# A change to a kernel

A Trainium2 kernel in raw Bass. Each change is traced through the code before it is run; then its result is given, and at the end why.

## The inputs

The reference program's inputs, by name, type and shape:

~~~text
L0_attn_x: float32 [16, 256, 128]
L0_attn_W: float32 [128, 512]
L0_attn_b: float32 [512]
L0_attn_input_bias: float32 [128]
L0_attn_scale: float32 [128]
L0_ffn_rW1: float32 [64, 128]
L0_ffn_rb1: float32 [64]
L0_ffn_ln_g: float32 [64]
L0_ffn_ln_b: float32 [64]
L0_ffn_rW2: float32 [8, 64]
L0_ffn_rb2: float32 [8]
L0_ffn_qW: float32 [8, 128, 128]
L0_ffn_qb: float32 [8, 128]
L0_ffn_kW: float32 [8, 128, 128]
L0_ffn_kb: float32 [8, 128]
L0_ffn_vW: float32 [8, 128, 128]
L0_ffn_vb: float32 [8, 128]
L0_ffn_oW: float32 [8, 128, 128]
L0_ffn_ob: float32 [8, 128]
~~~

## The kernel

This version passes the check below. Parts that the changes do not touch are left out, as marked.

~~~python
import concourse.bass as bass
from concourse import mybir
from contextlib import ExitStack
fp32 = mybir.dt.float32
bf16 = mybir.dt.bfloat16
u32 = mybir.dt.uint32
ALU = mybir.AluOpType
ACT = mybir.ActivationFunctionType
AX = mybir.AxisListType
B, T, D = 16, 256, 128
TILES = B * T // 128
NE, H, DH = 8, 16, 8
R = D // 2
PAIRS = H // 2
UNITS = 2 * PAIRS
CAP = 10.0
SCALE = float(DH) ** -0.5
# ... lines 18 to 23 stand in the diff
    with ctx:
        def sb(name, shape, dt=fp32):
            return ctx.enter_context(nc.sbuf_tensor(name, shape, dt))
# ... lines 27 to 30 left out
        w_gates = sb("w_gates", [128, 4 * D])
# ... lines 32 to 35 left out
        scale_bc = sb("scale_bc", [128, D])
# ... lines 37 to 39 left out
        lng_bc = sb("lng_bc", [128, R])
        lnb_bc = sb("lnb_bc", [128, R])
# ... lines 42 to 45 left out
        o_w = sb("o_w", [128, PAIRS * D])
        q_b = sb("q_b", [128, PAIRS])
        k_b = sb("k_b", [128, PAIRS])
        v_b = sb("v_b", [128, H * NE * DH])
        ob_w = sb("ob_w", [128, D])
# ... lines 51 to 64 stand in the diff
        e_f = sb("e_f", [128, T])
        th_i = sb("th_i", [128, T])
# ... lines 67 to 75 left out
        rdn = sb("rdn", [128, T])
        hid = sb("hid", [128, T])
# ... lines 78 to 95 stand in the diff
        hr_T = sb("hr_T", [128, 128])
        lg = sb("lg", [128, 2 * NE])
# ... lines 98 to 109 left out
        k_m = [sb(f"k_m{i}", [128, T]) for i in range(2)]
# ... lines 111 to 119 left out
        ps_tt = ps("ps_t", [128, 1024])
        ps_t = [ps_tt[:, i * 512:(i + 1) * 512] for i in range(2)]
        ps_mv = ps("ps_mv", [128, 1024])
        ps_m, ps_v = ps_mv[:, 0:512], ps_mv[:, 512:1024]
        small_m = ps_m[:, 0:T]
        def row_halves(tab, n=2):
# ... lines 126 to 136 stand in the diff
        s = {n: sem(n) for n in names}
        block = ctx.enter_context(nc.Block())
        def seq(tab, g, per):
            return tab[:, bass.ds(g * per, per)]
        def bc(ap, n):
            return ap.rearrange("p (a o) -> p a o", o=1).to_broadcast([ap.shape[0], ap.shape[1], n])
        def tile2(ap):
            return ap.rearrange("p (a b) -> p a b", a=2)
        def over_tiles(ap):
            return ap.rearrange("p (o r) -> p o r", o=1).to_broadcast([128, 2, ap.shape[1]])
        def exists(n):
            return not isinstance(n, int) or 0 <= n <= LAST
        @block.sync
        def _(sp):
# ... lines 151 to 164 left out
            sp.dma_start(q_w[:, :], qW).then_inc(s["w_in"], 16)
            sp.dma_start(k_w[:, :], kW).then_inc(s["w_in"], 16)
            sp.dma_start(v_w[:, :], vW).then_inc(s["w_in"], 16)
            sp.dma_start(v_b[:, :], vb.to_broadcast([128, H * NE * DH])).then_inc(s["w_in"], 16)
            sp.dma_start(o_w[:, :], oW).then_inc(s["w_in"], 16)
            sp.dma_start(xs[:, 6 * D:16 * D].rearrange("p (a d) -> p a d", a=10), xv[:, 6:16, :]).then_inc(s["x_in"], 16)
            sp.dma_start(xs[:, 16 * D:].rearrange("p (a d) -> p a d", a=TILES - 16), xv[:, 16:, :]).then_inc(s["x_in"], 16)
            yv = out.rearrange("b (h p) d -> p (b h) d", p=128)
            with sp.Fori(0, B) as b:
                sp.wait_ge(s["y_ready"], b + 1)
                sp.dma_start(yv[:, bass.ds(2 * b, 2), :], tile2(seq(xs, b, 2 * D))).then_inc(s["y_out"], 16)
            sp.wait_ge(s["y_out"], 16 * B)
        @block.gpsimd
        def _(pool):
            pool.memset(ident[:, :], 0.0).then_inc(s["zero"], 1)
# ... lines 180 to 193 stand in the diff
                pool.tensor_tensor(e_z[:, :], e_i[:, :], g_z[:, :], ALU.mult).then_inc(s["ez_ready"], 1)
            def tokens_in(q):
                pool.tensor_copy(x_cur[:, :], x_hT[:, :]).then_inc(s["xcur_ready"], 1)
            def scaled(n, p, r):
# ... lines 198 to 200 left out
                for h in range(2):
                    pr = tile2(prob[u][:, h * 512:(h + 1) * 512])
                    pool.tensor_tensor(pr, pr, bc(fac[:, u * 4 + 2 * h:u * 4 + 2 * h + 2], T),
                                       ALU.mult).then_inc(s["scaled_ready"], 1)
            def summed(n, p, b):
                pool.wait_ge(s["om_ready"], n + 1)
                if p == 0:
                    if not (isinstance(b, int) and b == 0):
                        pool.wait_ge(s["out_ps"], b)
                    pool.wait_ge(s["gT_ready"], b + 1)
                pool.tensor_tensor(o_sum[:, p * T:(p + 1) * T], o_m[:, 0:T], o_m[:, T:2 * T],
                                   ALU.add).then_inc(s["osum_ready"], 1)
                if p == 0:
                    pool.tensor_copy(g_cur[:, :], g_T[:, :]).then_inc(s["gcur_ready"], 1)
# ... lines 215 to 225 stand in the diff
                if exists(n - 5):
                    summed(n - 5, (p - 5) % PAIRS, b if p >= 5 else b - 1)
# ... lines 228 to 251 stand in the diff
                for p in range(PAIRS):
                    cycle(b, p, b + 1, b + 2, b + 3)
# ... lines 254 to 266 left out
        def _(act):
# ... lines 268 to 275 left out
            act.wait_ge(s["b_ready"], 3)
            def normed_t(q, bank=None):
                act.wait_ge(s["xn_ps"], q + 1)
                dst = row_halves(x_nT) if bank is None else x_nT[:, :]
                src = from_halves() if bank is None else bank[:, 0:T]
                act.activation(dst, src, ACT.Copy).then_inc(s["xnT_ready"], 1)
            def forget_input(q):
                act.wait_ge(s["fi_ps"], q + 1)
                act.activation(e_f[:, :], ps_m[:, 0:T], ACT.Exp, bias=b_gates[:, 1:2])
                act.activation(th_i[:, :], ps_m[:, T:2 * T], ACT.Tanh, bias=b_ti[:, 0:1],
                               scale=1.0 / CAP).then_inc(s["th_ready"], 1)
            def input_exp(q):
                act.wait_ge(s["th_ready"], q + 1)
                act.activation(e_i[:, :], th_i[:, :], ACT.Exp, scale=CAP).then_inc(s["ei_ready"], 1)
            def output_z(q, bank=ps_m):
# ... lines 291 to 302 stand in the diff
                src = from_halves() if bank is None else bank[:, 0:T]
                act.activation(dst, src, ACT.Copy).then_inc(s["xhT_ready"], 1)
            def router_hidden_t(q, bank=None):
                act.wait_ge(s["hrT_ps"], q + 1)
                dst = row_halves(hr_T, 1) if bank is None else hr_T[:, :]
                src = from_halves(1) if bank is None else bank[:, 0:128]
                act.activation(dst, src, ACT.Relu).then_inc(s["hrT_ready"], 1)
# ... lines 310 to 312 left out
            def choices_t(q, bank=None):
                def dst(tab):
                    return row_halves(tab) if bank is None else tab[:, :]
                src = from_halves() if bank is None else bank[:, 0:T]
# ... lines 317 to 321 left out
            def k_evac(n, p):
                act.wait_ge(s["q_ready"], n + 1)
                act.activation(k_m[p % 2][:, :], ps_m[:, T:2 * T], ACT.Identity, bias=k_b[:, p:p + 1],
                               scale=SCALE).then_inc(s["k_ready"], 1)
# ... lines 326 to 332 left out
            def to_sbuf(n, p, r):
                act.wait_ge(s["pT_ps"], 2 * n + r + 1)
                dst = probT[2 * (p % 2) + r][:, :].rearrange("p (i o q) -> p o i q", o=2, q=64)
                act.activation(dst, ps_tt[:, :].rearrange("p (o i q) -> p o i q", o=2, q=64),
                               ACT.Copy).then_inc(s["pT_ready"], 1)
            def cycle(b, p, q2, q1, q0):
                n = PAIRS * b + p
                if exists(n - 3):
                    to_sbuf(n - 3, (p - 3) % PAIRS, 0)
# ... lines 342 to 348 stand in the diff
                if q2 is not None and p == 4:
# ... lines 350 to 372 stand in the diff
            output_z(0, ps_s[0])
            normed_t(1, ps_v)
            act.wait_ge(s["sf_ready"], 4)
            forget_input(1)
# ... lines 377 to 381 left out
            hidden_tokens(0, ps_s[1])
            act.wait_ge(s["w_small"], 16 * NSMALL)
            act.mul(k_b[:, :], k_b[:, :], SCALE).then_inc(s["kb_ready"], 1)
# ... lines 385 to 387 left out
            act.wait_ge(s["kb_ready"], 1)
            act.wait_ge(s["qk_ps"], 1)
# ... lines 390 to 396 stand in the diff
                for p in range(PAIRS):
                    cycle(b, p, b + 1, b + 2, b + 3)
# ... lines 399 to 408 left out
        def _(dve):
            dve.memset(rw2[:, :], 0.0).then_inc(s["tail_zero"], 1)
            dve.memset(ob_w[:, :], 0.0).then_inc(s["tail_zero"], 1)
            dve.wait_ge(s["ident_ready"], 1)
            for r in range(2):
# ... lines 414 to 432 stand in the diff
                    dve.tensor_scalar(x_n[:, j * D:(j + 1) * D], x_tiles(q)[j], mv1[:, 2 * j:2 * j + 1],
# ... lines 434 to 446 stand in the diff
                dve.tensor_tensor_scan(run_m[:, :], s_f[:, :], e_i[:, :], 1.0, ALU.mult, ALU.max).then_inc(s["m_ready"], 1)
                dve.tensor_tensor_scan(run_n[:, :], s_f[:, :], e_i[:, :], 0.0, ALU.mult, ALU.add).then_inc(s["n_ready"], 1)
            def stabilized(q):
                dve.wait_ge(s["m_ready"], q + 1)
                dve.wait_ge(s["n_ready"], q + 1)
                dve.scalar_tensor_tensor(run_n[:, :], run_m[:, :], 1e-6, run_n[:, :], ALU.mult, ALU.add).then_inc(s["nm_ready"], 1)
            def denominators(q):
                dve.wait_ge(s["oz_ready"], q + 1)
                dve.wait_ge(s["nm_ready"], q + 1)
                dve.scalar_tensor_tensor(dn[:, :], g_o[:, :], 1.0, run_n[:, :], ALU.add, ALU.mult).then_inc(s["dn_ready"], 1)
            def denominator_chunk(q, k):
                if k == 0:
                    dve.wait_ge(s["dn_ready"], q + 1)
                dve.reciprocal(rdn[:, k * 64:(k + 1) * 64], dn[:, k * 64:(k + 1) * 64]).then_inc(s["rdn_ready"], 1)
            def scan_c(q):
                dve.wait_ge(s["ez_ready"], q + 1)
                dve.tensor_tensor_scan(run_c[:, :], s_f[:, :], e_z[:, :], 0.0, ALU.mult, ALU.add).then_inc(s["c_ready"], 1)
            def hidden(q):
# ... lines 465 to 485 stand in the diff
                    dve.tensor_scalar(x_n2[:, j * D:(j + 1) * D], x_tiles(q)[j], mv2[:, 2 * j:2 * j + 1],
                                      rs2[:, j:j + 1], ALU.subtract, ALU.mult).then_inc(s["xn2_ready"], 1)
            def router_hidden(q, bank=small_m):
                dve.wait_ge(s["hr_ps"], q + 1)
                dve.tensor_tensor(tile2(hr[:, :]), tile2(bank[:, 0:2 * R]), over_tiles(rb1_bc[:, :]),
# ... lines 491 to 498 stand in the diff
            def router_normed(q):
                dve.wait_ge(s["hrg_ready"], 2 * q + 2)
                dve.wait_ge(s["rs3_ready"], q + 1)
                for j in range(2):
                    dve.scalar_tensor_tensor(hr_b[:, j * R:(j + 1) * R], hr_g[:, j * R:(j + 1) * R], rs3[:, j:j + 1],
                                             lnb_bc[:, :], ALU.mult, ALU.add).then_inc(s["hrb_ready"], 1)
            def logits(q):
                dve.wait_ge(s["lg_ps"], q + 1)
                dve.tensor_tensor(tile2(lg[:, :]), tile2(ps_m[:, 0:2 * NE]), over_tiles(rb2_bc[:, :]),
                                  ALU.add).then_inc(s["lg_ready"], 1)
# ... lines 509 to 532 left out
            def gates(q):
# ... lines 534 to 540 left out
                for r in range(2):
                    step(dve.tensor_tensor(tile2(g_e[:, r * 2 * NE:(r + 1) * 2 * NE]),
                                           tile2(goh[:, :])[:, :, r * NE:(r + 1) * NE], bc(g[r], NE), ALU.mult), q)
                assert steps[0] == TOP_STEPS
                dve.tensor_tensor(tile2(goh[:, :])[:, :, 2 * NE:3 * NE], tile2(g_e[:, 0:2 * NE]), tile2(g_e[:, 2 * NE:4 * NE]),
                                  ALU.add).then_inc(s["goh_ready"], 1)
            def masks(q, bank=ps_m):
                dve.wait_ge(s["mask_ps"], q + 1)
                dve.tensor_scalar(seq(mask, q, 2 * T), bank[:, :], 1.0, None, ALU.mult).then_inc(s["mask_ready"], 1)
            def q_evac(n, p, b, bank=ps_m):
                if p == 0:
                    dve.wait_ge(s["mask_ready"], b + 1)
                dve.wait_ge(s["qk_ps"], n + 1)
# ... lines 554 to 559 stand in the diff
                                  over_tiles(v_b[:, p * 128:(p + 1) * 128]), ALU.add).then_inc(s["v_ready"], 1)
            def maxes(n, p, r, heads=(0, 1)):
# ... lines 562 to 568 left out
            def factors(n, p, b):
# ... lines 570 to 576 left out
                dve.tensor_tensor(f4, f4, g4, ALU.mult).then_inc(s["fac_ready"], 1)
            def masked(n, b):
                dve.wait_ge(s["pv_ps"], n + 1)
                if not (isinstance(n, int) and n == 0):
                    dve.wait_ge(s["osum_ready"], n)
                dve.tensor_tensor(o_m[:, :], ps_v[:, :], seq(mask, b, 2 * T), ALU.mult).then_inc(s["om_ready"], 1)
            def finished(b):
                dve.wait_ge(s["out_ps"], b + 1)
                dve.tensor_tensor(seq(xs, b, 2 * D), ps_m[:, 0:2 * D], seq(xs, b, 2 * D), ALU.add).then_inc(s["y_ready"], 1)
            def cycle(b, p, q2, q1, q0):
# ... lines 587 to 652 stand in the diff
            dve.wait_ge(s["xn_ps"], 1)
# ... lines 654 to 661 stand in the diff
            for k in range(4):
# ... lines 663 to 672 stand in the diff
            normed_mid(0)
            scans(1)
            stabilized(1)
            router_hidden(0, ps_v)
# ... lines 677 to 680 left out
            denominator_chunk(1, 0)
            denominator_chunk(1, 1)
# ... lines 683 to 716 left out
        def _(pe):
            pe.wait_ge(s["ident_ready"], 1)
            pe.wait_ge(s["w_first"], 16 * 3)
            HALVES = (0, 64)
            def product(dst, left, right, start=True, stop=True):
                for o in HALVES:
                    last = pe.matmul(dst[o:o + 64, :], left[:, o:o + 64], right, start=start, stop=stop,
                                     skip_group_check=not (start and stop))
                return last
            def transpose2(bank, src, done):
                for j in range(2):
                    last = product(bank[:, j * 128:(j + 1) * 128], src[:, j * 128:(j + 1) * 128], ident[:, :])
                last.then_inc(s[done], 1)
            def transpose_rows(src, done, n=2):
                for j in range(n):
                    for o in HALVES:
# ... lines 733 to 740 stand in the diff
                elif q2 is not None and p == 4:
# ... lines 742 to 753 stand in the diff
                if q2 is not None and p == 4:
# ... lines 755 to 760 stand in the diff
            def forget_input(q):
                pe.wait_ge(s["xnT_ready"], q + 1)
                product(ps_m[:, 0:T], w_gates[:, D:2 * D], x_nT[:, :])
                product(ps_m[:, T:2 * T], w_gates[:, 0:D], x_nT[:, :]).then_inc(s["fi_ps"], 1)
            def output_z(q, bank=ps_m):
                product(bank[:, 0:T], w_gates[:, 2 * D:3 * D], x_nT[:, :])
                product(bank[:, T:2 * T], w_gates[:, 3 * D:4 * D], x_nT[:, :]).then_inc(s["oz_ps"], 1)
            def hidden_t(q, bank=ps_m):
                pe.wait_ge(s["h_ready"], q + 1)
                transpose2(bank, hid, "h_ps")
            def routed_t(q, bank=small_m):
                pe.wait_ge(s["xn2_ready"], 2 * q + 2)
                transpose2(bank, x_n2, "xn2_ps")
            def router_hidden(q, bank=small_m):
                pe.wait_ge(s["xhT_ready"], q + 1)
                for j in range(2):
                    last = product(bank[:, j * R:(j + 1) * R], x_hT[:, j * 128:(j + 1) * 128], rw1[:, :])
                last.then_inc(s["hr_ps"], 1)
# ... lines 779 to 781 left out
            def logits(q):
                pe.wait_ge(s["hrT_ready"], q + 1)
                product(ps_m[:, 0:2 * NE], hr_T[:, :], rw2[:, :]).then_inc(s["lg_ps"], 1)
# ... lines 785 to 787 left out
            def masks(q, bank=ps_m):
# ... lines 789 to 792 left out
            def qk_proj(p, bank=ps_m):
                product(bank[:, 0:T], q_w[:, p * 128:(p + 1) * 128], x_cur[:, :])
                product(bank[:, T:2 * T], k_w[:, p * 128:(p + 1) * 128], x_cur[:, :]).then_inc(s["qk_ps"], 1)
            def v_proj(p, bank=ps_v):
                for c in range(2):
# ... lines 798 to 811 stand in the diff
                            last = pe.matmul(ps_s[r][:, h * 512 + j * T:h * 512 + (j + 1) * T],
                                             q_m[p % 2][64 * h:64 * h + 64, r * T + j * 128:r * T + (j + 1) * 128],
                                             k_m[p % 2][64 * h:64 * h + 64, :], start=True, stop=True)
                    last.then_inc(s["scores_ready"], 1)
            def keys_wait(n, r):
                pe.wait_ge(s["scaled_ready"], 4 * n + 2 * r + 2)
                if r == 1 or exists(n - 1):
# ... lines 819 to 845 left out
            def project_pairs(b, pairs):
                pe.wait_ge(s["osum_ready"], PAIRS * b + pairs[-1] + 1)
                for p in pairs:
                    for half in range(2):
                        last = product(ps_m[:, half * 128:(half + 1) * 128],
                                       o_sum[:, p * T + half * 128:p * T + (half + 1) * 128],
                                       o_w[:, p * D:(p + 1) * D], start=False, stop=(p == PAIRS - 1))
                if pairs[-1] == PAIRS - 1:
                    last.then_inc(s["out_ps"], 1)
            def project(b):
# ... lines 856 to 881 stand in the diff
                if p == 4 and q2 is not None:
# ... lines 883 to 888 stand in the diff
                if exists(n - 3):
# ... lines 890 to 902 stand in the diff
                    if p == PAIRS - 1:
# ... lines 904 to 909 stand in the diff
                if final:
                    project_gates(b)
                    project_pairs(b, range(PAIRS - 5))
                if exists(n - 4):
# ... lines 914 to 933 stand in the diff
            normed_t(1, ps_v)
            pe.wait_ge(s["th_ready"], 1)
            forget_input(1)
            output_z(1, ps_s[0][:, 512:1024])
            hidden_t(0, ps_s[1])
            pe.wait_ge(s["w_small"], 16 * NSMALL)
            routed_t(0, ps_v)
            router_hidden(0, ps_v)
            pe.wait_ge(s["hr_ready"], 1)
            router_hidden_t(0, ps_v)
            pe.wait_ge(s["th_ready"], 2)
            logits(0)
            pe.wait_ge(s["w_in"], 16 * 5)
            pe.wait_ge(s["xcur_ready"], 1)
            pe.wait_ge(s["oz_ready"], 1)
            qk_proj(0, ps_s[0])
            v_proj(0, ps_t[1])
            pe.wait_ge(s["lg_ready"], 1)
            choices_t(0, ps_v)
# ... lines 953 to 959 stand in the diff
            for p in range(PAIRS):
                cycle(0, p, 1, 2, 3)
            with pe.Fori(1, B - 3) as b:
# ... lines 963 to 1027 left out
~~~

## The check

Each version is built for the chip and then run in the instruction-level simulator with its race detector on. The run must end, and the outputs must be finite and agree with the reference within bounds. A version can fail by a data race, a semaphore race, a deadlock, NaN or inf, wrong values, a read of memory that it has not written, or a refusal by the build. The simulator fills memory that was never written with NaN and refuses most reads of bytes that still belong to an earlier tile.

## Change 1, to the kernel above

~~~diff
--- before.py
+++ after.py
@@ -18,6 +18,7 @@
 NSMALL = 11
 TOP_STEPS = 7
 LAST = B * PAIRS - 1
+K_ON_DVE = (1, 3, 7)
 def xlstm_moe_attention(nc, x, W, b4, ib, scale, rW1, rb1, ln_g, ln_b, rW2, rb2,
                         qW, qb, kW, kb, vW, vb, oW, ob, out):
     ctx = ExitStack()
@@ -51,14 +52,12 @@
         ident = sb("ident", [128, 128])
         expand = sb("expand", [128, 2 * 128], bf16)
         expert = sb("expert", [128, NE], u32)
-        mhalf = sb("mhalf", [128, 2])
         fence = sb("fence", [128, 1])
         xs = sb("xs", [128, TILES * D])
         gate = sb("gate", [128, 2 * TILES])
         mask = sb("mask", [128, B * 2 * T], bf16)
         st1 = sb("st1", [128, 12])
         mv1 = sb("mv1", [128, 4])
-        ve1 = sb("ve1", [128, 2])
         rs1 = sb("rs1", [128, 2])
         x_n = sb("x_n", [128, T])
         x_nT = sb("x_nT", [128, T])
@@ -78,18 +77,15 @@
         h_tok = sb("h_tok", [128, T])
         sq = sb("sq", [128, T])
         ssq = sb("ssq", [128, 2])
-        ms = sb("ms", [128, 2])
         rms = sb("rms", [128, 2])
         st2 = sb("st2", [128, 12])
         mv2 = sb("mv2", [128, 4])
-        ve2 = sb("ve2", [128, 2])
         rs2 = sb("rs2", [128, 2])
         x_n2 = sb("x_n2", [128, T])
         x_hT = sb("x_hT", [128, T])
         hr = sb("hr", [128, 2 * R])
         st3 = sb("st3", [128, 12])
         mv3 = sb("mv3", [128, 4])
-        ve3 = sb("ve3", [128, 2])
         rs3 = sb("rs3", [128, 2])
         hr_g = sb("hr_g", [128, 2 * R])
         hr_b = sb("hr_b", [128, 2 * R])
@@ -126,11 +122,11 @@
             return tab[:, 0:n * 128].rearrange("p (j o q) -> p o j q", o=2, q=64)
         def from_halves(n=2):
             return ps_mv[:, :].rearrange("p (o c) -> p o c", o=2)[:, :, 0:n * 64].rearrange("p o (j q) -> p o j q", q=64)
-        names = """x_in x_first x_next w_in w_first w_small kb_ready zero ident_ready consts b_ready tail_zero expand_ready
-        stats1 mv1_ready ve1_ready rs1_ready xn_ready xn_ps xnT_ready fi_ps th_ready ei_ready oz_ps oz_ready
+        names = """scale_ready x_in x_first x_next w_in w_first w_small kb_ready zero ident_ready consts b_ready tail_zero expand_ready
+        stats1 mv1_ready rs1_ready xn_ready xn_ps xnT_ready fi_ps th_ready ei_ready oz_ps oz_ready
         sfa_ready sf_ready m_ready n_ready nm_ready dn_ready rdn_ready ez_ready c_ready h_ready
-        h_ps ssq_ready htok_ready ms_ready rms_ready h3_ready x1_ready stats2 mv2_ready ve2_ready rs2_ready xn2_ready
-        xn2_ps xhT_ready hr_ps hr_ready stats3 mv3_ready ve3_ready rs3_ready hrg_ready hrb_ready
+        h_ps ssq_ready htok_ready rms_ready h3_ready x1_ready stats2 mv2_ready rs2_ready xn2_ready
+        xn2_ps xhT_ready hr_ps hr_ready stats3 mv3_ready rs3_ready hrg_ready hrb_ready
         hrT_ps hrT_ready lg_ps lg_ready top place onehot diff_ready ediff_ready goh_ready goh_ps ohT_ready gT_ready mask_ps mask_ready
         gcur_ready xcur_ready qk_ps q_ready k_ready v_ps v_ready scores_ready negmax_ready probs_ready rden_ready
         fac_ready scaled_ready pT_ps pT_ready pv_ps om_ready osum_ready out_ps y_ready y_out""".split()
@@ -180,14 +176,19 @@
             pool.wait_ge(s["zero"], 1)
             pool.affine_select(out=ident[:, :], in_=ident[:, :], compare_op=ALU.not_equal, fill=1.0, base=0,
                                pattern=[[-1, 128]], channel_multiplier=1).then_inc(s["ident_ready"], 1)
-            pool.memset(mhalf[:, :], -0.5).then_inc(s["consts"], 1)
             for e in range(NE):
                 pool.memset(expert[:, e:e + 1], e).then_inc(s["consts"], 1)
             pool.memset(goh[:, :], 0.0).then_inc(s["consts"], 1)
-            pool.wait_ge(s["consts"], 10)
-            def rsqrt(dst, src, given, done, q):
-                pool.wait_ge(s[given], q + 1)
-                pool.tensor_tensor(dst[:, :], src[:, :], mhalf[:, :], ALU.pow).then_inc(s[done], 1)
+            pool.wait_ge(s["consts"], 9)
+            def rsqrt(dst, mv, given, done, q):
+                pool.wait_ge(s[given], 2 * q + 2)
+                pool.tensor_scalar(dst[:, :], tile2(mv[:, :])[:, :, 1], 1e-5, -0.5, ALU.add, ALU.pow).then_inc(s[done], 1)
+            def hidden_scaled(q):
+                pool.wait_ge(s["ssq_ready"], 2 * q + 2)
+                pool.tensor_scalar(rms[:, :], ssq[:, :], D * 1e-8, -0.5, ALU.add, ALU.pow).then_inc(s["rms_ready"], 1)
+                pool.wait_ge(s["htok_ready"], q + 1)
+                pool.tensor_tensor(tile2(h_tok[:, :]), tile2(h_tok[:, :]), over_tiles(scale_bc[:, :]),
+                                   ALU.mult).then_inc(s["h3_ready"], 1)
             def input_times_z(q):
                 pool.wait_ge(s["oz_ready"], q + 1)
                 pool.wait_ge(s["ei_ready"], q + 1)
@@ -215,11 +216,11 @@
             def cycle(b, p, q2, q1, q0):
                 n = PAIRS * b + p
                 if q2 is not None and p == 0:
-                    rsqrt(rms, ms, "ms_ready", "rms_ready", q2)
+                    hidden_scaled(q2)
                 if q2 is not None and p == 1:
-                    rsqrt(rs2, ve2, "ve2_ready", "rs2_ready", q2)
-                if q0 is not None and p == 2:
-                    rsqrt(rs1, ve1, "ve1_ready", "rs1_ready", q0)
+                    rsqrt(rs2, mv2, "mv2_ready", "rs2_ready", q2)
+                if q0 is not None and p == 4:
+                    rsqrt(rs1, mv1, "mv1_ready", "rs1_ready", q0)
                 if q2 is not None and p == 6:
                     pool.wait_ge(s["qk_ps"], n + 2)
                     pool.wait_ge(s["xhT_ready"], q2 + 1)
@@ -228,24 +229,26 @@
                 if q2 is not None and p == 6:
                     tokens_in(q2)
                 if q2 is not None and p == 3:
-                    rsqrt(rs3, ve3, "ve3_ready", "rs3_ready", q2)
+                    rsqrt(rs3, mv3, "mv3_ready", "rs3_ready", q2)
                 if q1 is not None and p == 4:
                     input_times_z(q1)
                 if exists(n - 1):
                     scaled(n - 1, (p - 1) % PAIRS, 0)
                     scaled(n - 1, (p - 1) % PAIRS, 1)
-            rsqrt(rs1, ve1, "ve1_ready", "rs1_ready", 0)
-            rsqrt(rs1, ve1, "ve1_ready", "rs1_ready", 1)
+            rsqrt(rs1, mv1, "mv1_ready", "rs1_ready", 0)
+            rsqrt(rs1, mv1, "mv1_ready", "rs1_ready", 1)
             input_times_z(0)
             pool.wait_ge(s["c_ready"], 1)
             input_times_z(1)
-            rsqrt(rms, ms, "ms_ready", "rms_ready", 0)
-            rsqrt(rs2, ve2, "ve2_ready", "rs2_ready", 0)
-            rsqrt(rs3, ve3, "ve3_ready", "rs3_ready", 0)
             pool.wait_ge(s["w_small"], 16 * NSMALL)
+            pool.tensor_scalar(scale_bc[:, :], scale_bc[:, :], D ** 0.5, None, ALU.mult).then_inc(s["scale_ready"], 1)
+            pool.wait_ge(s["scale_ready"], 1)
+            hidden_scaled(0)
+            rsqrt(rs2, mv2, "mv2_ready", "rs2_ready", 0)
+            rsqrt(rs3, mv3, "mv3_ready", "rs3_ready", 0)
             pool.wait_ge(s["xhT_ready"], 1)
             tokens_in(0)
-            rsqrt(rs1, ve1, "ve1_ready", "rs1_ready", 2)
+            rsqrt(rs1, mv1, "mv1_ready", "rs1_ready", 2)
             for p in range(PAIRS):
                 cycle(0, p, 1, 2, 3)
             with pool.Fori(1, B - 3) as b:
@@ -291,12 +294,15 @@
                 act.wait_ge(s["oz_ps"], q + 1)
                 act.activation(g_o[:, :], bank[:, 0:T], ACT.Exp, bias=b_no[:, 0:1], scale=-1.0)
                 act.activation(g_z[:, :], bank[:, T:2 * T], ACT.Tanh, bias=b_gates[:, 3:4]).then_inc(s["oz_ready"], 1)
-            def hidden_tokens(q, bank=ps_m):
+            def hidden_tokens(q, bank=None):
                 act.wait_ge(s["h_ps"], q + 1)
                 for j in range(2):
-                    act.activation(sq[:, j * 128:(j + 1) * 128], bank[:, j * 128:(j + 1) * 128], ACT.Square,
+                    src = from_halves()[:, :, j, :] if bank is None else tile2(bank[:, j * 128:(j + 1) * 128])
+                    act.activation(tile2(sq[:, j * 128:(j + 1) * 128]), src, ACT.Square,
                                    accum_out=ssq[:, j:j + 1]).then_inc(s["ssq_ready"], 1)
-                act.activation(h_tok[:, :], bank[:, 0:T], ACT.Copy).then_inc(s["htok_ready"], 1)
+                dst = row_halves(h_tok) if bank is None else h_tok[:, :]
+                src = from_halves() if bank is None else bank[:, 0:T]
+                act.activation(dst, src, ACT.Copy).then_inc(s["htok_ready"], 1)
             def routed_t(q, bank=None):
                 act.wait_ge(s["xn2_ps"], q + 1)
                 dst = row_halves(x_hT) if bank is None else x_hT[:, :]
@@ -342,7 +348,9 @@
                 if q1 is not None and p == 2:
                     input_exp(q1)
                 exp(n, p, 0, 0)
-                if q1 is not None and p == 0:
+                if q2 is not None and p == 0:
+                    hidden_tokens(q2)
+                if q1 is not None and p == 1 and isinstance(b, int) and b == 0:
                     normed_t(q1)
                 if q2 is not None and p == 2:
                     routed_t(q2)
@@ -350,23 +358,25 @@
                     router_hidden_t(q2)
                 if q2 is not None and p == 5:
                     choices_t(q2)
+                if q0 is not None and p == 6:
+                    normed_t(q0)
                 for c in range(1, 4):
                     exp(n, p, 0, c)
                 if exists(n - 3):
                     to_sbuf(n - 3, (p - 3) % PAIRS, 1)
                 exp(n, p, 1, 0)
-                if exists(n + 1):
+                if exists(n + 1) and p not in K_ON_DVE:
                     k_evac(n + 1, (p + 1) % PAIRS)
                 for c in range(1, 4):
                     exp(n, p, 1, c)
-                if q1 is not None and p == 0:
+                if q1 is not None and p == 1 and isinstance(b, int) and b == 0:
                     forget_input(q1)
-                if q1 is not None and p == 1:
+                if q1 is not None and p == 2:
                     output_z(q1)
                 if q2 is not None and p == 4:
                     gate_exp(q2)
-                if q1 is not None and p == 7:
-                    hidden_tokens(q1)
+                if q0 is not None and p == 6:
+                    forget_input(q0)
             normed_t(0, ps_v)
             forget_input(0)
             input_exp(0)
@@ -390,7 +400,6 @@
             act.activation(k_m[0][:, :], ps_s[0][:, T:2 * T], ACT.Identity, bias=k_b[:, 0:1],
                            scale=SCALE).then_inc(s["k_ready"], 1)
             choices_t(0, ps_v)
-            hidden_tokens(1, ps_t[0])
             for p in range(PAIRS):
                 cycle(0, p, 1, 2, 3)
             with act.Fori(1, B - 3) as b:
@@ -414,19 +423,17 @@
                 src = ident[:, r * NE:(r + 1) * NE].rearrange("p (o e f) -> p o e f", o=1, f=1)
                 dst = expand[:, r * 128:(r + 1) * 128].rearrange("p (h e d) -> p h e d", h=2, e=NE)
                 dve.tensor_copy(dst, src.to_broadcast([128, 2, NE, DH])).then_inc(s["expand_ready"], 1)
-            def moments(st, mv, ve, src, n_stats, n_mv, n_ve, q):
+            def moments(st, mv, src, n_stats, n_mv, q):
                 for j in range(2):
                     dve.bn_stats(st[:, 6 * j:6 * j + 6], src[j]).then_inc(s[n_stats], 1)
                 dve.wait_ge(s[n_stats], 2 * q + 2)
                 dve.memset(fence[:, :], 0.0)
                 for j in range(2):
                     dve.bn_aggr(mv[:, 2 * j:2 * j + 2], st[:, 6 * j:6 * j + 6]).then_inc(s[n_mv], 1)
-                dve.wait_ge(s[n_mv], 2 * q + 2)
-                dve.tensor_scalar(ve[:, :], tile2(mv[:, :])[:, :, 1], 1e-5, None, ALU.add).then_inc(s[n_ve], 1)
             def x_tiles(q):
                 return [xs[:, bass.ds(q * 2 * D + j * D, D)] for j in range(2)]
             def moments_in(q):
-                moments(st1, mv1, ve1, x_tiles(q), "stats1", "mv1_ready", "ve1_ready", q)
+                moments(st1, mv1, x_tiles(q), "stats1", "mv1_ready", q)
             def normed_in(q):
                 dve.wait_ge(s["rs1_ready"], q + 1)
                 for j in range(2):
@@ -434,13 +441,10 @@
                                       rs1[:, j:j + 1], ALU.subtract, ALU.mult).then_inc(s["xn_ready"], 1)
             def forget_chunk(q, k):
                 dve.reciprocal(s_f[:, k * 64:(k + 1) * 64], e_f[:, k * 64:(k + 1) * 64]).then_inc(s["sf_ready"], 1)
-            def forget_chunks(q, first):
-                if first == 0:
-                    dve.wait_ge(s["th_ready"], q + 1)
-                    dve.tensor_scalar(e_f[:, :], e_f[:, :], 1.0, None, ALU.add).then_inc(s["sfa_ready"], 1)
-                    dve.wait_ge(s["sfa_ready"], q + 1)
-                for k in range(first, first + 2):
-                    forget_chunk(q, k)
+            def forget_add(q):
+                dve.wait_ge(s["th_ready"], q + 1)
+                dve.tensor_scalar(e_f[:, :], e_f[:, :], 1.0, None, ALU.add).then_inc(s["sfa_ready"], 1)
+                dve.wait_ge(s["sfa_ready"], q + 1)
             def scans(q):
                 dve.wait_ge(s["sf_ready"], 4 * q + 4)
                 dve.wait_ge(s["ei_ready"], q + 1)
@@ -465,21 +469,16 @@
                 dve.wait_ge(s["c_ready"], q + 1)
                 dve.wait_ge(s["rdn_ready"], 4 * q + 4)
                 dve.tensor_tensor(hid[:, :], run_c[:, :], rdn[:, :], ALU.mult).then_inc(s["h_ready"], 1)
-            def mean_square(q):
-                dve.wait_ge(s["ssq_ready"], 2 * q + 2)
-                dve.tensor_scalar(ms[:, :], ssq[:, :], 1.0 / D, 1e-8, ALU.mult, ALU.add).then_inc(s["ms_ready"], 1)
             def residual(q):
-                dve.wait_ge(s["htok_ready"], q + 1)
+                dve.wait_ge(s["h3_ready"], q + 1)
                 dve.wait_ge(s["rms_ready"], q + 1)
                 for j in range(2):
-                    h_j = h_tok[:, j * D:(j + 1) * D]
-                    dve.scalar_tensor_tensor(h_j, h_j, rms[:, j:j + 1], scale_bc[:, :], ALU.mult,
-                                             ALU.mult).then_inc(s["h3_ready"], 1)
-                dve.wait_ge(s["h3_ready"], 2 * q + 2)
-                dve.tensor_tensor(seq(xs, q, 2 * D), seq(xs, q, 2 * D), h_tok[:, :], ALU.add).then_inc(s["x1_ready"], 1)
+                    x_j = x_tiles(q)[j]
+                    dve.scalar_tensor_tensor(x_j, h_tok[:, j * D:(j + 1) * D], rms[:, j:j + 1], x_j, ALU.mult,
+                                             ALU.add).then_inc(s["x1_ready"], 1)
             def moments_mid(q):
-                dve.wait_ge(s["x1_ready"], q + 1)
-                moments(st2, mv2, ve2, x_tiles(q), "stats2", "mv2_ready", "ve2_ready", q)
+                dve.wait_ge(s["x1_ready"], 2 * q + 2)
+                moments(st2, mv2, x_tiles(q), "stats2", "mv2_ready", q)
             def normed_mid(q):
                 dve.wait_ge(s["rs2_ready"], q + 1)
                 for j in range(2):
@@ -491,8 +490,9 @@
                                   ALU.add).then_inc(s["hr_ready"], 1)
             def router_moments(q):
                 dve.wait_ge(s["hr_ready"], q + 1)
-                moments(st3, mv3, ve3, [hr[:, j * R:(j + 1) * R] for j in range(2)], "stats3", "mv3_ready", "ve3_ready", q)
+                moments(st3, mv3, [hr[:, j * R:(j + 1) * R] for j in range(2)], "stats3", "mv3_ready", q)
             def router_weighted(q):
+                dve.wait_ge(s["mv3_ready"], 2 * q + 2)
                 for j in range(2):
                     dve.scalar_tensor_tensor(hr_g[:, j * R:(j + 1) * R], hr[:, j * R:(j + 1) * R], mv3[:, 2 * j:2 * j + 1],
                                              lng_bc[:, :], ALU.subtract, ALU.mult).then_inc(s["hrg_ready"], 1)
@@ -554,6 +554,9 @@
                 qp = bank[:, 0:T].rearrange("p (o t) -> p o t", o=1).to_broadcast([128, 2, T])
                 dve.scalar_tensor_tensor(tile2(q_m[p % 2][:, :]), qp, q_b[:, p:p + 1], tile2(seq(mask, b, 2 * T)),
                                          ALU.add, ALU.mult).then_inc(s["q_ready"], 1)
+            def k_evac(n, p):
+                dve.tensor_scalar(k_m[p % 2][:, :], ps_m[:, T:2 * T], SCALE, k_b[:, p:p + 1], ALU.mult,
+                                  ALU.add).then_inc(s["k_ready"], 1)
             def v_evac(n, p, bank=ps_v):
                 dve.wait_ge(s["v_ps"], n + 1)
                 dve.tensor_tensor(tile2(v_m[p][:, :]), tile2(bank[:, 0:2 * 128]),
@@ -587,66 +590,70 @@
                 n = PAIRS * b + p
                 if exists(n - 5):
                     masked(n - 5, b if p >= 5 else b - 1)
-                if q2 is not None and p == 3:
-                    router_hidden(q2)
                 if p == 5 and exists(n - PAIRS):
                     finished(b - 1)
                 if q2 is not None and p == 6:
                     masks(q2)
                 maxes(n, p, 0)
                 maxes(n, p, 1, (0,))
+                if q2 is not None and p == 2:
+                    router_hidden(q2)
                 if q2 is not None and p == 4:
                     logits(q2)
                 if exists(n + 1):
                     v_evac(n + 1, (p + 1) % PAIRS)
                 maxes(n, p, 1, (1,))
-                if q2 is not None and p == 0:
-                    mean_square(q2)
                 if exists(n + 1):
                     q_evac(n + 1, (p + 1) % PAIRS, b if p + 1 < PAIRS else b + 1)
-                if q1 is not None and p == 7:
-                    hidden(q1)
+                    if p in K_ON_DVE:
+                        k_evac(n + 1, (p + 1) % PAIRS)
                 if q2 is not None and p == 0:
                     residual(q2)
+                    moments_mid(q2)
                 if q2 is not None and p == 1:
                     normed_mid(q2)
-                if q0 is not None and p == 1:
-                    moments_in(q0)
-                if q1 is not None and p == 1:
-                    forget_chunks(q1, 0)
-                if q2 is not None and p == 3:
+                if q2 is not None and p == 2:
                     router_moments(q2)
                     router_weighted(q2)
-                if q1 is not None and p == 3:
-                    scans(q1)
+                if q1 is not None and p == 2:
+                    if isinstance(b, int) and b == 0:
+                        forget_add(q1)
+                        forget_chunk(q1, 0)
+                    forget_chunk(q1, 1)
                 if q2 is not None and p == 3:
                     router_normed(q2)
-                if q1 is not None and p == 4:
-                    stabilized(q1)
+                if q1 is not None and p == 3:
+                    forget_chunk(q1, 2)
                 if q2 is not None and p == 4:
                     choose(q2)
-                if q1 is not None and p == 5:
+                if q1 is not None and p == 4:
+                    forget_chunk(q1, 3)
+                    scans(q1)
+                    stabilized(q1)
                     denominators(q1)
-                if q0 is not None and p == 6:
+                if q0 is not None and p == 5:
                     normed_in(q0)
                 if q1 is not None and p == 6:
                     scan_c(q1)
                 if exists(n - 1):
                     factors(n - 1, (p - 1) % PAIRS, b if p >= 1 else b - 1)
-                if q2 is not None and p == 0:
-                    moments_mid(q2)
-                if q1 is not None and p == 2:
-                    forget_chunks(q1, 2)
+                if q0 is not None and p == 2:
+                    moments_in(q0)
                 if q2 is not None and p == 4:
                     gates(q2)
-                if q1 is not None and p == 5:
+                if q1 is not None and p == 4:
                     denominator_chunk(q1, 0)
                     denominator_chunk(q1, 1)
+                if q1 is not None and p == 5:
+                    denominator_chunk(q1, 2)
                 if q1 is not None and p == 6:
-                    denominator_chunk(q1, 2)
                     denominator_chunk(q1, 3)
+                    hidden(q1)
+                if q0 is not None and p == 7:
+                    forget_add(q0)
+                    forget_chunk(q0, 0)
             dve.wait_ge(s["x_first"], 16)
-            dve.wait_ge(s["consts"], 10)
+            dve.wait_ge(s["consts"], 9)
             moments_in(0)
             normed_in(0)
             moments_in(1)
@@ -654,8 +661,9 @@
             normed_in(1)
             dve.wait_ge(s["x_next"], 16)
             moments_in(2)
-            forget_chunks(0, 0)
-            forget_chunks(0, 2)
+            forget_add(0)
+            for k in range(4):
+                forget_chunk(0, k)
             scans(0)
             stabilized(0)
             denominators(0)
@@ -663,10 +671,11 @@
                 denominator_chunk(0, k)
             scan_c(0)
             hidden(0)
-            forget_chunks(1, 0)
+            forget_add(1)
+            forget_chunk(1, 0)
+            forget_chunk(1, 1)
+            forget_chunk(1, 2)
             dve.wait_ge(s["w_small"], 16 * NSMALL)
-            mean_square(0)
-            forget_chunk(1, 2)
             residual(0)
             moments_mid(0)
             forget_chunk(1, 3)
@@ -733,8 +742,12 @@
                         last = pe.transpose((ps_m, ps_v)[o // 64][:, j * 64:(j + 1) * 64], src[o:o + 64, j * 128:(j + 1) * 128],
                                             ident[o:o + 64, o:o + 64])
                 last.then_inc(s[done], 1)
-            def small_rows_wait(b, p, q2, q1, n):
-                if q1 is not None and p == 0:
+            def first(b):
+                return isinstance(b, int) and b == 0
+            def small_rows_wait(b, p, q2, q1, q0, n):
+                if q2 is not None and p == 0:
+                    pe.wait_ge(s["h_ready"], q2 + 1)
+                elif q1 is not None and p == 1 and first(b):
                     pe.wait_ge(s["xn_ready"], 2 * q1 + 2)
                 elif q2 is not None and p == 2:
                     pe.wait_ge(s["xn2_ready"], 2 * q2 + 2)
@@ -742,12 +755,16 @@
                     pe.wait_ge(s["hrb_ready"], 2 * q2 + 2)
                 elif q2 is not None and p == 5:
                     pe.wait_ge(s["goh_ready"], q2 + 1)
+                elif q0 is not None and p == 6:
+                    pe.wait_ge(s["xn_ready"], 2 * q0 + 2)
                 else:
                     return
-                ps_m_free(b, p, q2, q1)
+                ps_m_free(b, p, q2, q1, q0)
                 ps_v_emptied(n)
-            def small_rows(p, q2, q1):
-                if q1 is not None and p == 0:
+            def small_rows(b, p, q2, q1, q0):
+                if q2 is not None and p == 0:
+                    transpose_rows(hid, "h_ps")
+                if q1 is not None and p == 1 and first(b):
                     transpose_rows(x_n, "xn_ps")
                 if q2 is not None and p == 2:
                     transpose_rows(x_n2, "xn2_ps")
@@ -755,6 +772,8 @@
                     transpose_rows(hr_b, "hrT_ps", 1)
                 if q2 is not None and p == 5:
                     transpose_rows(goh, "goh_ps")
+                if q0 is not None and p == 6:
+                    transpose_rows(x_n, "xn_ps")
             def normed_t(q, bank=small_m):
                 pe.wait_ge(s["xn_ready"], 2 * q + 2)
                 transpose2(bank, x_n, "xn_ps")
@@ -798,14 +817,14 @@
                     last = product(bank[:, c * 128:(c + 1) * 128], x_cur[:, c * 128:(c + 1) * 128],
                                    v_w[:, p * 128:(p + 1) * 128])
                 last.then_inc(s["v_ps"], 1)
-            def scores(n, b, p, q2, q1):
+            def scores(n, b, p, q2, q1, q0):
                 pe.wait_ge(s["k_ready"], n + 1)
                 for r in range(2):
                     if exists(n - 1):
                         pe.wait_ge(s["probs_ready"], 4 * (2 * (n - 1) + r + 1))
                     for j in range(2):
                         if r == 1 and j == 1:
-                            small_rows_wait(b, p, q2, q1, n)
+                            small_rows_wait(b, p, q2, q1, q0, n)
                             if exists(n - 3):
                                 keys_wait(n - 3, 1)
                         for h in range(2):
@@ -856,26 +875,26 @@
                 project_gates(b)
                 project_pairs(b, range(PAIRS - 1))
                 project_pairs(b, range(PAIRS - 1, PAIRS))
-            def ps_m_free(b, p, q2, q1):
-                if p == 0 and q2 is not None:
-                    pe.wait_ge(s["htok_ready"], q2 + 1)
-                if p == 1 and q1 is not None:
+            def ps_m_free(b, p, q2, q1, q0):
+                if p == 2 and q1 is not None and first(b):
                     pe.wait_ge(s["th_ready"], q1 + 1)
-                if p == 2 and q1 is not None:
+                if p == 3 and q1 is not None:
                     pe.wait_ge(s["oz_ready"], q1 + 1)
-                if p == 3 and q2 is not None:
-                    pe.wait_ge(s["hr_ready"], q2 + 1)
-                if p == 5 and not (isinstance(b, int) and b == 0):
+                if p == 5 and not first(b):
                     pe.wait_ge(s["y_ready"], b)
                 if p == 6 and q2 is not None:
                     pe.wait_ge(s["mask_ready"], q2 + 1)
+                if p == 7 and q0 is not None:
+                    pe.wait_ge(s["th_ready"], q0 + 1)
             def ps_v_emptied(n):
                 if exists(n - 5):
                     pe.wait_ge(s["om_ready"], n - 4)
                 else:
                     pe.wait_ge(s["v_ready"], n + 1)
-            def small_rows_read(p, q2, q1):
-                if p == 0 and q1 is not None:
+            def small_rows_read(b, p, q2, q1, q0):
+                if p == 0 and q2 is not None:
+                    pe.wait_ge(s["htok_ready"], q2 + 1)
+                if p == 1 and q1 is not None and first(b):
                     pe.wait_ge(s["xnT_ready"], q1 + 1)
                 if p == 2 and q2 is not None:
                     pe.wait_ge(s["xhT_ready"], q2 + 1)
@@ -883,6 +902,8 @@
                     pe.wait_ge(s["hrT_ready"], q2 + 1)
                 if p == 5 and q2 is not None:
                     pe.wait_ge(s["gT_ready"], q2 + 1)
+                if p == 6 and q0 is not None:
+                    pe.wait_ge(s["xnT_ready"], q0 + 1)
             def cycle(b, p, q2, q1, q0):
                 n = PAIRS * b + p
                 final = isinstance(n, int) and n == LAST
@@ -890,13 +911,15 @@
                     if isinstance(n, int) and not exists(n - 5):
                         keys_wait(n - 3, 0)
                     to_keys(n - 3, (p - 3) % PAIRS, 0)
-                scores(n, b, p, q2, q1)
-                small_rows(p, q2, q1)
+                scores(n, b, p, q2, q1, q0)
+                small_rows(b, p, q2, q1, q0)
                 if exists(n - 3):
                     to_keys(n - 3, (p - 3) % PAIRS, 1)
                 if exists(n + 1):
-                    ps_m_free(b, p, q2, q1)
-                    small_rows_read(p, q2, q1)
+                    ps_m_free(b, p, q2, q1, q0)
+                    small_rows_read(b, p, q2, q1, q0)
+                if q2 is not None and p == 2:
+                    router_hidden(q2)
                 if q2 is not None and p == 4:
                     logits(q2)
                 if exists(n + 1):
@@ -904,6 +927,8 @@
                         pe.wait_ge(s["xcur_ready"], b + 2)
                     ps_v_emptied(n)
                     v_proj((p + 1) % PAIRS)
+                    if q2 is not None and p == 2:
+                        pe.wait_ge(s["hr_ready"], q2 + 1)
                     if q2 is not None and p == 4:
                         pe.wait_ge(s["lg_ready"], q2 + 1)
                     qk_proj((p + 1) % PAIRS)
@@ -914,20 +939,19 @@
                     if final:
                         ps_v_emptied(n)
                     values(n - 4, (p - 4) % PAIRS, n + 2 if exists(n + 1) else n + 1)
-                if (p == 4 and exists(n - PAIRS)) or (q1 is not None and p in (0, 1, 7)) or (q2 is not None and p in (2, 5)):
+                if ((p == 4 and exists(n - PAIRS)) or (q1 is not None and (p == 2 or (p == 1 and first(b))))
+                        or (q2 is not None and p == 5) or (q0 is not None and p == 6)):
                     pe.wait_ge(s["k_ready"], n + 2)
-                if q1 is not None and p == 0:
+                if q1 is not None and p == 1 and first(b):
                     forget_input(q1)
-                if q1 is not None and p == 1:
+                if q1 is not None and p == 2:
                     output_z(q1)
-                if q2 is not None and p == 2:
-                    router_hidden(q2)
                 if p == 4 and exists(n - PAIRS):
                     project(b - 1)
                 if q2 is not None and p == 5:
                     masks(q2)
-                if q1 is not None and p == 7:
-                    hidden_t(q1)
+                if q0 is not None and p == 6:
+                    forget_input(q0)
             normed_t(0, ps_v)
             forget_input(0)
             output_z(0, ps_s[0])
@@ -953,7 +977,6 @@
             pe.wait_ge(s["expand_ready"], 2)
             pe.wait_ge(s["hrT_ready"], 1)
             masks(0)
-            hidden_t(1, ps_t[0])
             pe.wait_ge(s["oz_ready"], 2)
             pe.wait_ge(s["htok_ready"], 1)
             pe.wait_ge(s["q_ready"], 1)
~~~

### Trace

1. Diff, in order.
- Constants and buffers: `K_ON_DVE = (1, 3, 7)` is added. `mhalf`, `ve1/2/3` and `ms` go, with their semaphores; `scale_ready` is new.
- Pool: `consts` falls to 9. `rsqrt` reads `mv` directly. `hidden_scaled` is new, `scale_bc` is rescaled once, and `rs1` moves to p=4.
- ACT: `hidden_tokens` reads both halves of `ps_mv` at p=0. `normed_t`/`forget_input` move to p=6 for q0 (p=1 in b=0), `output_z` moves to p=2, and `k_evac` is skipped for p in `K_ON_DVE`.
- DVE: `moments` loses its last op and wait. `residual` is fused. `k_evac` is new. The forget/denominator chunks are re-placed.
- PE: small rows at p=0 (hid), p=1 of b=0 and p=6 (x_n). `router_hidden` runs before `v_proj` at p=2. The waits are re-keyed and prologue `hidden_t(1, ps_t[0])` goes.

2. Constants. Pool makes 8 `expert` memsets and one `goh` memset, so `wait_ge(s["consts"], 9)` is exact on Pool and DVE.

3. Arithmetic. The old rms was (ssq/D + 1e-8)^-0.5 = D^0.5·(ssq + D·1e-8)^-0.5. The new code has `ssq, D * 1e-8, -0.5` and `scale_bc` times `D ** 0.5`: equal. The rescale runs once, after `w_small`, and `scale_ready` guards the read. `tile2(mv)[:, :, 1]` has shape [128,2], matching `rs`. All these Pool operands are in SBUF. Immediate add then pow on Pool is two elementwise ops; the Trainium skill does not list the op set, though the removed Pool instruction already used pow.

4. Does DVE read `mv` before it lands, now that `wait_ge(s[n_mv], ...)` is gone? `normed_in` waits `rs1_ready`, which Pool raises after `mv1_ready` 2q+2; `normed_mid` does the same through rs2. `router_weighted` has its own `mv3_ready` wait. Overwriting what Pool reads is safe too: each next `moments` follows a DVE wait on the matching rs.

5. `residual`: `h3_ready` is raised once per q and waited at q+1. `x1_ready` is raised twice and waited at 2q+2. The in-place `x_j` has identical input and output patterns. `h_tok` is written by ACT, scaled by Pool after `htok_ready`, and read by DVE after `h3_ready`. ACT's next write is a whole b later, behind the `h_ps` chain.

6. `hidden_tokens`: `transpose_rows` puts block j, half o at bank o, columns 64j..64j+63. `from_halves()[:, :, j, :]` is therefore [128,2,64], 128 features of one token. Square accumulates them into `ssq[:, j:j+1]`. Does the accumulator cover both free dims? The Trainium skill's activation-tables page says the accumulator output adds results along the free dim, per instruction; a two-dim free pattern is still one instruction's elements. `tile2(sq)` matches its shape. A small residual risk remains.

7. p=0 handshake at n=0. PE `small_rows_wait` wants `h_ready` 2. The removed prologue `hidden_t(1)` wanted the same value before cycle 0, so DVE's unprinted prologue supplies `hidden(1)`. PE transposes, ACT reads, Pool starts on `ssq_ready` 4, and PE waits `htok_ready` 2 before `v_proj`/`qk_proj`. DVE reaches `residual(1)` after `q_evac(1)`. Pool's `hidden_scaled` precedes its `scaled(n-1)`, but ACT's `hidden_tokens` needs only `exp(n,0,0,0)` and the transposes. The latter need `keys_wait(n-3,1)`, whose `scaled_ready` count is supplied in Pool cycle n-2. No cycle closes.

8. Middle trip, b=5: q2=6, q1=7, q0=8. h for 7 is made at p=6 and transposed in b=6 as q2=7. Tile 8: moments p=2, rs1 p=4, `normed_in` p=5, transpose and forget p=6, `forget_add` and chunk 0 at p=7. In b=6, q1=8: chunks 1, 2, 3 at p=2, 3, 4, and scans at p=4 on `sf_ready` 4q+4. The denominator chunks 0,1 / 2 / 3 fall at p=4, 5, 6 before `hidden`.
In b=0, q1=2 gets its forget at p=1, add and chunks 0,1 at p=2: four increments as well. The last q0 is 15 at b=12, completed as q1 at b=13.

9. Overwrites in this shift. `forget_chunk(q0, 0)` at p=7 writes `s_f` after `scan_c(q1)` at p=6 on the same queue, and `hidden` has meanwhile waited `c_ready`. `e_f` is rewritten by ACT at p=6, behind `xn_ready` from DVE p=5, itself behind chunk 3 at p=4. `x_nT` is rewritten at p=6, after PE's `output_z` at p=2. `g_o` and `g_z` are written at the end of p=2 and read at p=4, and `scan_c` waits `ez_ready`.

10. `ps_m` occupancy. forget at p=6 is freed by `th_ready` at p=7, and in b=0 forget at p=1 is freed at p=2. `output_z` at p=2 is freed by `oz_ready` at p=3. project at p=4 is freed by `y_ready` at p=5, masks at p=5 by `mask_ready` at p=6. Each late writer first waits `k_ready` n+2. At p=6 `small_rows_wait` calls `ps_m_free`, whose mask wait is met by DVE's `masks` before `maxes`. `xnT_ready` is waited before `v_proj`, so ACT is off both banks.

11. p=2: PE `router_hidden` waits `xhT_ready` and writes `ps_m`; `v_proj` goes to the other bank; then `hr_ready` 2's counterpart q2+1 is waited before `qk_proj`. DVE runs `router_hidden` before `v_evac` and `q_evac`, the same order. ACT's `routed_t` comes before its remaining exps. No deadlock and no bank overlap.

12. `k_evac` on DVE. For p=1, n=1: `q_evac(2)` waited `qk_ps` 3, covering both halves of `qk_proj`. `tensor_scalar` does x·SCALE + `k_b`, and `k_b` was prescaled by ACT before `k_ready` 1, which precedes this through PE. It reads PSUM and writes SBUF fp32: legal.
Does `k_ready` from two engines make a semaphore race? ACT's next increment, k(3), waits `q_ready` 4, issued by DVE after k(2) in its queue. DVE's next waits a `qk_ps` that PE raised after `scores`, which waited the preceding `k_ready`. Increments are therefore totally ordered.

13. In `scores`, PE waits only `k_ready` for `q_m`. On DVE cycles `q_evac` precedes `k_evac` without a wait. The Trainium skill's PSUM page calls the VectorE queue strict FIFO, and its VectorE page describes a pipeline drain between ops, while warning that the drain does not make a same-engine read-after-write safe. Here the reader is PE, and the signal is the later op's completion: a 256-element `k_evac` following a 512-element write. That is the weakest ordering in the change, though the later completion follows the earlier op's end. The next write of the same `q_m`/`k_m` half comes two pairs later, behind `qk_ps`.

14. Weighing. No count, bank or buffer lacks a closing line. The riskiest new access is PE's read of `q_m` after a DVE `k_ready`, closed by `dve.tensor_scalar(k_m...).then_inc(s["k_ready"], 1)` following `q_evac` in one FIFO. The accumulating two-dim Square comes next. The version is expected to pass.

Verdict before the run: it passes the check (chance of passing: 80 in 100).

### Result

The version was refused by the build.

~~~text
AssertionError: tensor_scalar on nc.gpsimd: op0=add and op1=pow must each be one of bypass, add, subtract, mult, max, min, is_equal, is_gt, is_ge, is_le, is_lt, the Pool engine's TENSOR_SCALAR op set (neuron-cc: NCC_IXCG966 "Instruction engine check failed (Pool)"; a bit-vector op pair is a Vector-engine-only form there, NCC_IBIR766). not_equal and the bit-vector ops run on nc.vector.tensor_scalar; divide, pow, mod and abs_max on neither engine's tensor_scalar
  line 1048, in kernel: xlstm_moe_attention(nc, *args, out)
  line 173, in xlstm_moe_attention: @block.gpsimd
  line 238, in _: rsqrt(rs1, mv1, "mv1_ready", "rs1_ready", 0)
  line 185, in rsqrt: pool.tensor_scalar(dst[:, :], tile2(mv[:, :])[:, :, 1], 1e-5, -0.5, ALU.add, ALU.pow).then_inc(s[done], 1)
~~~

## Trying a fix

The build refuses a Pool `tensor_scalar` whose pair is `op0=add`, `op1=pow`: `pow` is outside the engine's TENSOR_SCALAR op set. The trace ends at line 185 inside `rsqrt`, reached from `rsqrt(rs1, mv1, "mv1_ready", "rs1_ready", 0)` at line 238, the first such call. The change set this off by replacing `pool.tensor_tensor(dst[:, :], src[:, :], mhalf[:, :], ALU.pow)` with the fused scalar form. Step 3 took the earlier `pow` as support, but that was another instruction. `hidden_scaled` has the same pair and would be refused next. A repair must keep the epsilon on Pool and raise to -0.5 by `tensor_tensor` with a table of -0.5. The add and the power then become two dependent Pool instructions, so a completion wait must stand between them. Restoring `mhalf` also makes `consts` 10.

~~~diff
--- before.py
+++ after.py
@@ -53,4 +53,5 @@
         expand = sb("expand", [128, 2 * 128], bf16)
         expert = sb("expert", [128, NE], u32)
+        mhalf = sb("mhalf", [128, 2])
         fence = sb("fence", [128, 1])
         xs = sb("xs", [128, TILES * D])
@@ -123,5 +124,6 @@
         def from_halves(n=2):
             return ps_mv[:, :].rearrange("p (o c) -> p o c", o=2)[:, :, 0:n * 64].rearrange("p o (j q) -> p o j q", q=64)
-        names = """scale_ready x_in x_first x_next w_in w_first w_small kb_ready zero ident_ready consts b_ready tail_zero expand_ready
+        names = """scale_ready ms_ready ve1_ready ve2_ready ve3_ready
+        x_in x_first x_next w_in w_first w_small kb_ready zero ident_ready consts b_ready tail_zero expand_ready
         stats1 mv1_ready rs1_ready xn_ready xn_ps xnT_ready fi_ps th_ready ei_ready oz_ps oz_ready
         sfa_ready sf_ready m_ready n_ready nm_ready dn_ready rdn_ready ez_ready c_ready h_ready
@@ -177,14 +179,19 @@
             pool.affine_select(out=ident[:, :], in_=ident[:, :], compare_op=ALU.not_equal, fill=1.0, base=0,
                                pattern=[[-1, 128]], channel_multiplier=1).then_inc(s["ident_ready"], 1)
+            pool.memset(mhalf[:, :], -0.5).then_inc(s["consts"], 1)
             for e in range(NE):
                 pool.memset(expert[:, e:e + 1], e).then_inc(s["consts"], 1)
             pool.memset(goh[:, :], 0.0).then_inc(s["consts"], 1)
-            pool.wait_ge(s["consts"], 9)
+            pool.wait_ge(s["consts"], 10)
+            def inv_root(dst, src, eps, added, done, q):
+                pool.tensor_scalar(dst[:, :], src, eps, None, ALU.add).then_inc(s[added], 1)
+                pool.wait_ge(s[added], q + 1)
+                pool.tensor_tensor(dst[:, :], dst[:, :], mhalf[:, :], ALU.pow).then_inc(s[done], 1)
             def rsqrt(dst, mv, given, done, q):
                 pool.wait_ge(s[given], 2 * q + 2)
-                pool.tensor_scalar(dst[:, :], tile2(mv[:, :])[:, :, 1], 1e-5, -0.5, ALU.add, ALU.pow).then_inc(s[done], 1)
+                inv_root(dst, tile2(mv[:, :])[:, :, 1], 1e-5, given.replace("mv", "ve"), done, q)
             def hidden_scaled(q):
                 pool.wait_ge(s["ssq_ready"], 2 * q + 2)
-                pool.tensor_scalar(rms[:, :], ssq[:, :], D * 1e-8, -0.5, ALU.add, ALU.pow).then_inc(s["rms_ready"], 1)
+                inv_root(rms, ssq[:, :], D * 1e-8, "ms_ready", "rms_ready", q)
                 pool.wait_ge(s["htok_ready"], q + 1)
                 pool.tensor_tensor(tile2(h_tok[:, :]), tile2(h_tok[:, :]), over_tiles(scale_bc[:, :]),
@@ -654,5 +661,5 @@
                     forget_chunk(q0, 0)
             dve.wait_ge(s["x_first"], 16)
-            dve.wait_ge(s["consts"], 9)
+            dve.wait_ge(s["consts"], 10)
             moments_in(0)
             normed_in(0)
~~~

Both refused pairs become an `add` from the allowed set and the `tensor_tensor` power that the passing kernel used. Each of the four sums has its own semaphore, raised once per q, so `q + 1` is exact. The in-place first write to `dst` follows the same DVE or ACT signals that guarded the fused write. The remaining risk is a second fault hidden by the early refusal, in the moved waits, the two-dimensional Square accumulation or the shared `k_ready`. Chance of passing: 70 in 100.

The patched version failed with a data race.

~~~text
PsumBankConflict: PSUM bank conflict (core 0): PE WRITE(ps_mv) and the earlier Activation READ(ps_mv) both use PSUM bank 7, partitions 0-31, and nothing orders them: the earlier instruction is Activation instruction #28 and engine PE is only synchronized with Activation instructions through #27. Two engines may not access one 2048-byte PSUM bank within the same 32-partition quadrant at the same time, reads included and whether or not their bytes overlap (here partitions 0-127 on Activation and 0-127 on PE): the bank is one single-ported RAM per partition and the hardware does not arbitrate. On trn2 the NEFF runs to completion and NRT reports TRAINIUM_NC_ERROR_TYPE_PSUM_COLLISION (NRT_EXEC_COMPLETED_WITH_ERR, code 1004), a colliding read can return corrupted data and a colliding Activation or DVE write is mostly dropped; measured for every pairing of a PE write, an Activation read or write and a DVE read or write in one block, clean across quadrants and across banks. Order the two with a semaphore wait, or put them on different banks. (neuron-cc's scheduler fences such pairs, in a pas
~~~

### A second try, on top of the first

The first try cured the refusal; the build passed and a fault it hid now shows. The message, cut at its end, has PE write `ps_mv` bank 7, partitions 0-127, unordered after Activation instruction #28; PE is synchronized only through #27. `product` writes 64 partitions at a time, so the 0-127 write points to `transpose_rows(hid, "h_ps")` in cycle 0, reaching `ps_v`. ACT's last prologue read there is `choices_t(0, ps_v)`, likely two copies whose final one raises `gT_ready`. Before the change, `small_rows_wait` at p=0 required `htok_ready` 2, raised by `hidden_tokens(1, ps_t[0])` after those copies. The change removed both. The waits at p=0 now, `h_ready` 2 and `v_ready` 1, do not cover the final copy. PE needs `gT_ready` 1 once before cycle 0; at p=5 `small_rows_read` already supplies that wait for later tiles.

~~~diff
--- before.py
+++ after.py
@@ -985,4 +985,5 @@
             pe.wait_ge(s["hrT_ready"], 1)
             masks(0)
+            pe.wait_ge(s["gT_ready"], 1)
             pe.wait_ge(s["oz_ready"], 2)
             pe.wait_ge(s["htok_ready"], 1)
~~~

The wait puts both copies of `choices_t(0, ps_v)` before the first transposes of cycle 0, so bank 7 is free. The other bank is covered by `q_ready` 1, whose DVE writer waits `mask_ready`. ACT raises `gT_ready` 1 without needing cycle 0, and PE issued the feeding transposes earlier, so no deadlock follows. The left-out body of `choices_t` and later cycles, not yet run when the conflict stopped the check, carry the remaining risk. Chance of passing: 72 in 100.

The patched version passed the check.

The passing run confirms the `add` then `pow` split and the `gT_ready` wait together; the patched version was not run on a chip. The patch cures both faults and gives up the single-instruction root. "Both refused pairs" is false: only `rsqrt`'s was refused, since the build stopped there. "A repair must keep the epsilon on Pool" is too strong: adding it on DVE, as the kernel did before the change, is also legal, and only the power has to leave the Pool `tensor_scalar`. That `choices_t` makes two copies is a guess at left-out lines. That DVE's `q_ready` 1 follows `mask_ready` rests on the printed `if p == 0:` wait of `q_evac`, but its prologue call is left out.

## Why change 1 failed

The deciding rule comes from the message: each ALU op must belong to the op set of the instruction that carries it, on that engine. Before the change the power was a Pool `tensor_tensor` with the exponent in a table. DVE added the epsilon beforehand, in `moments` and `mean_square`, so no Pool `tensor_scalar` held the power. The `scale_bc` rescale, a multiply with no second op, is allowed.

The first repaired run showed a second fault. The Trainium skill's PSUM page says that two engines may not access one bank in one quadrant at the same time, reads included. A wait for the producer of the data to be transposed need not free the bank that receives it. That takes a wait that covers the bank's last reader, which the old p=0 wait of PE had supplied through ACT's queue order.

On a chip. The build refuses this version, so no program exists and nothing reaches a chip.

The trace in hindsight. Step 3 went wrong. It visited the exact line but closed legality with "the removed Pool instruction already used pow", which carried a permission from one instruction to another, after noting that the op set was not known to it. The removed `mhalf` tensor, filled with -0.5 only to be the exponent, hinted that an immediate exponent might not be available. The step should have stayed open and become the leading suspicion; step 14 instead ranked PE's read of `q_m` as the riskiest access.

Step 14's "No count, bank or buffer lacks a closing line" is refuted by the run of the first try. Step 7 followed the p=0 handshake at n=0 for deadlock and for data, but did not ask who had last read `ps_v`. Step 1 had listed the re-keyed waits and the removed `hidden_t(1, ps_t[0])`; asking what else each of them had ordered would have found the gap. The patched version fills it and passes.

To carry over. When a change folds a Pool `tensor_tensor` into a `tensor_scalar` with immediates, check each ALU op against the op set of the new instruction on that engine; by the message, `pow` is in neither engine's `tensor_scalar`. When a change removes a wait, also ask which earlier reads and writes of a PSUM bank by another engine it had ordered, directly or through that engine's queue.
